# A change to a kernel

A Trainium2 kernel in raw Bass. Each change is traced through the code before it is run; then its result is given, and at the end why.

## The inputs

The reference program's inputs, by name, type and shape:

~~~text
L0_attn_x: float32 [8, 1024, 128]
L0_attn_W_in: float32 [512, 128]
L0_attn_conv_w: float32 [256, 4]
L0_attn_conv_b: float32 [256]
L0_attn_W_x: float32 [96, 256]
L0_attn_W_dt: float32 [256, 64]
L0_attn_b_dt: float32 [256]
L0_attn_A_log: float32 [256, 16]
L0_attn_Dp: float32 [256]
L0_attn_W_out: float32 [128, 256]
L0_ffn_Wqkv: float32 [384, 128]
L0_ffn_bqkv: float32 [384]
L0_ffn_Wo: float32 [128, 128]
L0_ffn_bo: float32 [128]
L0_ffn_g1: float32 [128]
L0_ffn_be1: float32 [128]
L0_ffn_g2: float32 [128]
L0_ffn_be2: float32 [128]
L0_ffn_Wg: float32 [8, 128]
L0_ffn_W1: float32 [8, 128, 512]
L0_ffn_b1: float32 [8, 512]
L0_ffn_W2: float32 [8, 512, 128]
L0_ffn_b2: float32 [8, 128]
~~~

## The kernel

This version passes the check below. Parts that the changes do not touch are left out, as marked.

~~~python
from contextlib import ExitStack
import concourse.bass as bass
from concourse import mybir
ALU = mybir.AluOpType
ACT = mybir.ActivationFunctionType
AX = mybir.AxisListType
F32 = mybir.dt.float32
BF16 = mybir.dt.bfloat16
I32 = mybir.dt.int32
P = 128
SEQS, LENGTH, D = 8, 1024, 128
DI, NST, RANK, TAPS = 256, 16, 64, 4
HEADS, HD, EXPERTS, DF = 4, 32, 8, 512
EPS = 1e-5
LINEAR_FROM = 30.0
HALF = 512
STEPS = SEQS * LENGTH // HALF
CH = DI // P
TT = HALF // P
RING = 4
CM_RING = 8
GROUPS, GT = 16, 4
BLK = 32
BLKS = P // BLK
POS = BLK // SEQS
CAP = SEQS * LENGTH + P
# ... lines 27 to 29 left out
EARLY_FOLDS = EXPERTS
# ... lines 31 to 33 left out
def mamba(nc, sem, carrier, banks, pairs, sel, ident, half_neg, x, xt, w_in_t, conv_rows, per_channel, w_x_t, w_dt_t, w_out_t, x1, c_rows, rs, late_loads, s_late,
          biases, bias_parts, biases_in, bias_chain, w, arena, front, S, v_rows):
    ctx = ExitStack()
    def sb(name, shape, dt=F32):
        return ctx.enter_context(nc.sbuf_tensor(name, shape, dt))
    with ctx:
        ps_y, ps_bx = banks[0:2], banks[2:6]
        m1, m0 = banks[6:8]
# ... lines 42 to 56 left out
        eps = sb("eps", [P, TT])
# ... lines 58 to 60 left out
        rstd = sb("rstd", [P, TT, BLK])
        xnT = sb("xnT", [P, 2, TAPS - 1 + HALF])
        dbc = sb("dbc", [P, HALF])
        sp = front["xT"].rearrange("p (c l) -> p c l", c=CH)
        def both(first, second):
            return [first.rearrange("p (a b) -> p a b", a=second.shape[1]), second[:, :, :]]
        xc = both(front["qT"], sb("xc", [P, CH, HALF]))
        xd = sb("xd", [P, CH, HALF])
        zsT = sb("zsT", [P, 2, TT, DI])
        delta = both(front["xg"], sb("delta", [P, CH, HALF]))
        u = both(front["xn"], sb("u", [P, CH, HALF]))
        uT = both(front["vs"], sb("uT", [P, TT, DI]))
# ... lines 73 to 112 left out
        s_z = sem("z_ready")
# ... lines 114 to 573 left out
        def _(act):
# ... lines 575 to 588 left out
            def t_scale(t):
                act.wait_ge(s_trstd, 2 * t + 2)
                for j in range(TT):
                    i = act.activation(yg[:, 1, j * P:(j + 1) * P], m0[:, j * P:(j + 1) * P], ACT.Copy,
                                       scale=trstd[:, j:j + 1])
# ... lines 594 to 599 left out
            def f_xc(f):
# ... lines 601 to 603 left out
                for c in range(CH):
                    act.wait_ge(s_xc_mm, 2 * f + 1 + c)
                    act.activation(xc[parity(f)][:, c, :], bank_xc(f, c)[:, :], ACT.Silu,
                                   bias=cb[:, c:c + 1]).then_inc(s_xc, 1)
# ... lines 608 to 649 left out
            def decay(g, n):
# ... lines 651 to 655 left out
                for c in range(CH):
                    e = act.activation(abuf[:, n % RING, c, :], delta[parity(g)][:, c, :], ACT.Exp,
                                       scale=aneg[:, c, n:n + 1])
                e.then_inc(s_a, 1)
            def scaled(g, n):
# ... lines 661 to 665 left out
                for j in range(TT):
                    i = act.activation(ub[:, n // 2 % 2, j, :], uT[parity(g)][:, j, :], ACT.Copy,
                                       scale=bT[:, parity(g), j, n:n + 1])
# ... lines 669 to 682 left out
            def norm_ahead(j):
# ... lines 684 to 687 left out
                for i in range(TT):
                    c = (j * TT + i) * D
                    a = act.activation(front["xn"][:, c:c + D], front["xg"][:, c:c + D], ACT.Identity,
                                       bias=front["shift"][:, i:i + 1], scale=front["rstd"][:, i:i + 1])
                a.then_inc(S["b_normed"], 1)
            def copy_k(j):
                act.wait_ge(S["kz_cleared"], 16 * (j + 1))
                act.wait_ge(S["k_projected"], j + 1)
                kz = quarters[:, j, 0:TT * HEADS * P].rearrange("p (i h k) -> p i h k", i=TT, h=HEADS)
# ... lines 697 to 708 stand in the diff
                    norm_ahead(0)
                if n == 12:
                    norm_ahead(1)
                if n == 15:
                    act.wait_ge(S["b_transposed"], 2)
                    act.wait_ge(s_delta, STEPS)
                    act.activation(front["xT"][:, HALF:2 * HALF], m1[:, :], ACT.Copy).then_inc(S["xT_copied"], 1)
                if n == 6:
                    act.wait_ge(S["b_transposed"], 1)
                    act.wait_ge(s_delta, STEPS)
                    act.activation(front["xT"][:, 0:HALF], m1[:, :], ACT.Copy).then_inc(S["xT_copied"], 1)
                if n == 8:
# ... lines 721 to 727 stand in the diff
            def step(g):
# ... lines 729 to 788 left out
        def _(dve):
# ... lines 790 to 879 left out
            def gap_of_norm():
                dve.wait_ge(s_late, 16 * len(late_loads))
                dve.tensor_tensor(w["gap"][:, :], w["norm1"][:, 1:2], w["norm1"][:, 0:1], ALU.subtract).then_inc(S["gap_chain"], 1)
                dve.wait_ge(S["gap_chain"], 1)
                dve.tensor_scalar(w["gap"][:, :], w["gap"][:, :], 1.0 / D, None, ALU.mult).then_inc(S["gap_chain"], 1)
            def fold_w1(e):
                dve.wait_ge(S["weights_summed"], e + 1)
                dve.scalar_tensor_tensor(out=w["w1"][:, e, :], in0=w["w1"][:, e, :], scalar=w["norm1"][:, 0:1],
                                         in1=ps_bx[e % 4][:, :], op0=ALU.mult, op1=ALU.add).then_inc(S["w1_folded"], 1)
            def v_ahead():
# ... lines 890 to 899 stand in the diff
                if n == 4:
# ... lines 901 to 1030 left out
                pool.tensor_tensor(front["rstd"][:, :], front["vare"][:, :], half_neg[:, :], ALU.pow).then_inc(S["b_rstd"], 1)
                pool.wait_ge(S["b_rstd"], 2 * j + 1)
                pool.tensor_tensor(front["shift"][:, :], front["nmean"][:, :], front["rstd"][:, :], ALU.mult)\
# ... lines 1034 to 1101 left out
def attention(nc, sem, carrier, banks, pairs, sel, ident, half_neg, w, shared, x1, v_rows, routed, expert_loads, sb, arena, front, S):
    ps_s, ps_p, ps_to, ps_ot = banks[0:4]
    a1 = banks[4]
    a0, a2 = banks[6:8]
# ... lines 1106 to 1111 stand in the diff
    xg, xn = (front["xg"].rearrange("p (a i d) -> p a i d", a=2, i=GT),
              front["xn"].rearrange("p (a i d) -> p a i d", a=2, i=GT))
    stat, mv, rstd, shift = (front[n] for n in ("stat", "mv", "rstd", "shift"))
# ... lines 1115 to 1120 stand in the diff
    vbd = halves[:, 2:4, 0:GT * BLKS * P].rearrange("p a (i b d) -> p a i b d", i=GT, b=BLKS)
    xb = sb("xb", [P, DEEP, GT, D])
    mx = sb("mx", [P, GT * HEADS])
    sub = sb("sub", [P, GT * HEADS, BLK])
# ... lines 1125 to 1127 left out
    rs = sb("rs", [P, GT * HEADS])
    o = sb("o", [P, GT, D])
    oT = sb("oT", [P, GT, P])
    r1 = sb("r1", [P, 2, GT, D])
# ... lines 1132 to 1138 stand in the diff
    part_of_d = sb("one_over_d", [P, 1])
    consts_l = sb("logit_constants", [P, 2, EXPERTS])
    lx = sb("logits_of_x", [P, DEEP, GT, EXPERTS])
    lsum = sb("logits_unscaled", [P, 2, GT, EXPERTS])
# ... lines 1143 to 1171 left out
    after = sb("place_after_done", [P, 1])
# ... lines 1173 to 1178 left out
    def due(s, q):
        j = (s - q) // 4
# ... lines 1181 to 1186 stand in the diff
        return [j for j in due(s, q) if j >= made]
    def sync(sp):
# ... lines 1189 to 1194 stand in the diff
                sp.sem_inc(carrier, 1)
            sp.dma_start(xg[:, j % 2, :, :].rearrange("p i d -> p (i d)"), x1_g[j]).then_inc(S[f"xg_loaded{j % 2}"], 16)
        def load_pk(j):
            if j >= DEEP:
                sp.wait_ge(S[f"rows_scattered{j % DEEP}"], 16 * GT * (j // DEEP))
                sp.sem_inc(carrier, 1)
            if j == GROUPS // 2:
                sp.wait_ge(S["x1_stored"], 16 * STEPS)
                sp.sem_inc(carrier, 1)
            for i in range(GT):
                sp.dma_start(pk[:, j % DEEP, i, D:2 * D], x1_g[j][:, :, i * D:(i + 1) * D])\
                  .then_inc(S[f"pk_x1_loaded{j % DEEP}"], 16)
        def store_v(j):
            sp.wait_ge(S["v_copied"], j + 1)
            sp.sem_inc(carrier, 1)
            if j >= 2:
# ... lines 1211 to 1216 stand in the diff
            if j < 2:
                sp.wait_ge(S["cleared"], j + 1)
# ... lines 1219 to 1237 left out
        def slot(s):
            if s == -9:
                load_x(2)
# ... lines 1241 to 1246 stand in the diff
                load_v(0)
            for j in later(s, 1, 1):
                load_v(j)
            for j in due(s, 12):
# ... lines 1251 to 1255 left out
        return slot
# ... lines 1257 to 1262 stand in the diff
                mm = pe.transpose(a0[:, i * P:(i + 1) * P], xn[:, j % 2, i, :], ident[:, :])
            mm.then_inc(S["b_transposed"], 1)
        def project_qk(j):
            pe.wait_ge(S["xT_copied"], j + 1)
# ... lines 1267 to 1276 stand in the diff
            mm.then_inc(S["v_projected"], 1)
        def scores(j):
            if j == 0:
                pe.wait_ge(S["masks_made"], 2)
            else:
                pe.wait_ge(S["max_subtracted"], j)
# ... lines 1283 to 1289 stand in the diff
                    mm = pe.matmul(ps_s[c, i * P:(i + 1) * P], qT[:, j % 2, i * P + b * BLK:i * P + (b + 1) * BLK],
                                   kz[:, j % 2, i, :, c], start=False, stop=i == GT - 1)
            mm.then_inc(S["scores"], 1)
# ... lines 1293 to 1347 left out
        def fold_gate(part):
# ... lines 1349 to 1353 left out
            pe.wait_ge(S["gap_chain"], 4)
# ... lines 1355 to 1358 left out
            pe.matmul(a2[:, 3 * EXPERTS:4 * EXPERTS], w["norm1"][:, 1:2].broadcast_to([P, P]), w["wg"][:, :],
                      start=True, stop=True)
            for i in range(GT):
# ... lines 1362 to 1367 stand in the diff
                pe.matmul(a2[:, 2 * P:2 * P + EXPERTS], ones[:, :], cum_h[:, :], start=True, stop=True).then_inc(S["table_summed"], 1)
            elif part == 1:
                pe.wait_ge(S["early_chain"], 1)
                pe.matmul(a2[:, 2 * P:2 * P + EXPERTS], ones[:, :], more[:, :], start=True, stop=True)\
# ... lines 1372 to 1379 left out
        def late_table(part):
# ... lines 1381 to 1386 left out
            else:
                left = TILES - EARLY_TILES
                pe.wait_ge(S["table_chain"], TABLE_STEPS - 1)
                for i in range(2):
                    mm = pe.transpose(a2[0:1, i * P:i * P + left], cols[0:left, i:i + 1], ident[0:left, 0:left])
                mm.then_inc(S["table_summed"], 1)
# ... lines 1393 to 1398 stand in the diff
                sum_values(j)
            for j in due(s, 10):
# ... lines 1401 to 1419 left out
            if s == 83:
# ... lines 1421 to 1426 stand in the diff
            act.activation(out[:, :], out[:, :], ACT.Exp, scale=-0.5).then_inc(s_out, 1)
        def b_root(j):
# ... lines 1429 to 1434 stand in the diff
            if j >= 1:
# ... lines 1436 to 1438 left out
        def norm1(j):
            act.wait_ge(S["r1_rstd"], 3 * j + 3)
            if j >= DEEP:
                act.wait_ge(S[f"rows_scattered{j % DEEP}"], 16 * GT * (j // DEEP))
            for i in range(GT):
                a = act.activation(pk[:, j % DEEP, i, 0:D], r1[:, j % 2, i, :], ACT.Identity, bias=shift1[:, i:i + 1],
                                   scale=rstd1[:, i:i + 1])
            a.then_inc(S["r1_normed"], 1)
        def copy_xT(j):
            act.wait_ge(S["b_transposed"], j + 1)
            if j >= 1:
                act.wait_ge(S["v_projected"], j)
            act.activation(xT[:, :], a0[:, :], ACT.Copy).then_inc(S["xT_copied"], 1)
        def copy_q(j):
# ... lines 1453 to 1465 stand in the diff
                act.wait_ge(S["probs_transposed"], j - 1)
                act.wait_ge(S["summed"], j - 1)
            act.activation(pr[:, j % 2, :, :], sub[:, :, :].rearrange("p (i h) k -> p i (h k)", h=HEADS), ACT.Exp, scale=SCALE)\
# ... lines 1469 to 1475 left out
        def copy_oT(j):
            act.wait_ge(S["o_transposed"], j + 1)
            if j >= 1:
# ... lines 1479 to 1485 stand in the diff
                exponent(j)
            for j in later(s, -4, 2):
                copy_xT(j)
            for j in due(s, 8):
                copy_oT(j)
# ... lines 1491 to 1496 stand in the diff
                r1_root(j)
            for j in due(s, 15):
                norm1(j)
        return slot
    def vector(dve):
# ... lines 1502 to 1510 left out
        def less_mean(out, mean, root, s_out, before, s_used, j):
            dve.wait_ge(s_out, before + 2)
            dve.wait_ge(s_used, j)
# ... lines 1514 to 1519 stand in the diff
        def b_stats(j):
# ... lines 1521 to 1544 stand in the diff
            dve.tensor_reduce(mx[:, :], sc, AX.X, ALU.max).then_inc(S["max_found"], 1)
# ... lines 1546 to 1548 left out
            dve.tensor_tensor(sub[:, :, :], sc, mx[:, :].unsqueeze(2).broadcast_to([P, GT * HEADS, BLK]),
                              ALU.subtract).then_inc(S["max_subtracted"], 1)
# ... lines 1551 to 1564 left out
        def residual(j):
            dve.wait_ge(S["attn_projected"], j + 1)
# ... lines 1567 to 1584 stand in the diff
                dve.wait_ge(S["r1_rstd"], 3 * j)
            stats(lambda i: r1[:, j % 2, i, :], stat1, mv1, S["r1_stats"], j)
# ... lines 1587 to 1618 left out
        def fold_gate_columns():
            scale = w["norm1"][:, 0:1]
            dve.tensor_scalar(gate[:, :], w["wg"][:, :], scale, None, ALU.mult)
            dve.memset(eps1[:, :], EPS)
            dve.memset(part_of_d[:, :], 1.0 / D).then_inc(S["gap_chain"], 1)
        def fold_gate(part):
            if part == 0:
                dve.wait_ge(S["weights_summed"], EARLY_FOLDS + 1)
                dve.tensor_tensor(w["wqk"][:, 3 * D:], gate[:, :], a2[:, 0:EXPERTS], ALU.subtract)\
                   .then_inc(S["gap_chain"], 1)
            else:
                dve.wait_ge(S["weights_summed"], EARLY_FOLDS + 2)
# ... lines 1631 to 1648 stand in the diff
            dve.memset(onesr[:, :], 1.0)
            dve.tensor_copy(region_parts[:, :], shared["split"][0:2, :])
            dve.memset(cum_h[:, :], 0.0).then_inc(S["kz_cleared"], 1)
            dve.wait_ge(S["kz_cleared"], 33)
# ... lines 1653 to 1688 left out
        def late_table(part):
# ... lines 1690 to 1719 left out
            else:
                left = TILES - EARLY_TILES
                dve.wait_ge(S["table_summed"], 6)
                dve.tensor_copy(shared["tiles"][0:1, :, EARLY_TILES:],
                                a2[0:1, 0:2 * P].rearrange("p (i t) -> p i t", i=2)[:, :, 0:left]).then_inc(chain, 1)
        def slot(s):
            if s == -9:
                fold_gate_columns()
            for j in due(s, 6):
# ... lines 1729 to 1739 stand in the diff
                r1_shift(j)
            for j in later(s, -9, 2):
# ... lines 1742 to 1744 left out
            for j in due(s, 18):
                place(j)
            for j in later(s, -11, 2):
# ... lines 1748 to 1753 stand in the diff
                clear_small()
# ... lines 1755 to 1763 left out
    def gpsimd(pool):
# ... lines 1765 to 1767 left out
        pool.affine_select(out=before[:, :], in_=before[:, :], compare_op=ALU.is_gt, fill=0.0, base=0,
                           pattern=[[1, P]], channel_multiplier=-1).then_inc(S["masks_made"], 1)
        pool.memset(padrow[:, 0:2 * D], 0.0).then_inc(S["masks_made"], 1)
        pool.tensor_copy(padrow[:, 2 * D:].bitcast(I32), shared["ids"][:, GT * GROUPS:]).then_inc(S["masks_made"], 1)
        def row(i):
            return w["rows"][:, i, :].unsqueeze(1).broadcast_to([P, GT, D])
        def norm_part(j):
            pool.wait_ge(S["b_rstd"], roots(j + 1))
# ... lines 1776 to 1790 stand in the diff
            pool.wait_ge(S["r1_rstd"], 3 * j + 2)
            if j >= 2:
                pool.wait_ge(S["one_hot"], j - 1)
            pool.tensor_tensor(lg[:, j % 2, :, :], lsum[:, j % 2, :, :],
                               rstd1[:, :].unsqueeze(2).broadcast_to([P, GT, EXPERTS]), ALU.mult).then_inc(S["lg_ready"], 1)
            pool.wait_ge(S["lg_ready"], 2 * j + 1)
            pool.tensor_tensor(lg[:, j % 2, :, :], lg[:, j % 2, :, :],
                               consts_l[:, 1:2, :].broadcast_to([P, GT, EXPERTS]), ALU.add).then_inc(S["lg_ready"], 1)
# ... lines 1799 to 1827 left out
def experts(nc, sem, banks, sel, ident, half_neg, w, shared, carrier, routed, out, sb, arena, R):
    RINGS = 8
# ... lines 1830 to 1835 left out
    rows = arena[:, :].rearrange("p (r i d) -> p r i d", r=RINGS, i=4)
    yT = sb("d_yT", [P, YT_RING, P])
    w1 = sb("w1_of_tile", [P, W1_RING, DF])
    hT = sb("hT", [P, 2, DF // P, P])
    scaled = sb("rows_scaled", [P, 4, D])
# ... lines 1841 to 1846 left out
    stat_a = sb("d_stat_a", [P, 4, 6])
# ... lines 1848 to 1858 stand in the diff
    def tiles_of(q):
        return min(4, WORK - 4 * q)
    def due(s, slot):
        q = (s - slot) // 4
        return [q] if (s - slot) % 4 == 0 and 0 <= q < QUADS else []
# ... lines 1864 to 1926 left out
    def tensor(pe):
        e = []
        def turn_y(t):
# ... lines 1930 to 1934 left out
            if t == 0:
                pe.wait_ge(R["q_copied"], GROUPS)
            else:
                pe.wait_ge(S["yT_copied"], t)
            pe.transpose(ps_yt[:, 0:P], rows[:, q % RINGS, i, 0:D], ident[:, :])\
              .then_inc(S["y_transposed"], 1)
# ... lines 1941 to 1946 stand in the diff
            pe.wait_ge(S["yT_copied"], t + 1)
# ... lines 1948 to 1952 left out
        def outward(t):
            q, i = divmod(t, 4)
# ... lines 1955 to 1961 stand in the diff
                e.extend(quad_of(0, q, mybir.EngineType.PE, EXPERTS - 1))
                if q < 3:
                    pe.wait_ge(R[("o_ready", "oT_copied", "lsum_ready")[q]], GROUPS)
                else:
                    pe.wait_ge(S["stats_a"], STATS[0] * (q - 3) + 1)
# ... lines 1967 to 1983 left out
    def scalar(act):
# ... lines 1985 to 1990 left out
        def relu(t):
            act.wait_ge(S["hidden_summed"], t + 1)
            if t >= 2:
                act.wait_ge(S["expert_summed"], t - 1)
            act.activation(hT[:, t % 2, :, :], ps_h[t % 2][:, :].rearrange("p (k t) -> p k t", t=P), ACT.Relu)\
               .then_inc(S["hidden_ready"], 1)
        def root(n, s_stats, s_out, s_used, q):
# ... lines 1998 to 2005 stand in the diff
        def norm_b(q, half):
            if half == 0:
                act.wait_ge(S["roots_b"], ROOT_STEPS[1] * (q + 1))
                if q >= 2:
                    act.wait_ge(S["res_ready"], 2 * (q - 1))
            for i in range(2 * half, min(2 * half + 2, tiles_of(q))):
                a = act.activation(z_out[:, q % 2, i, :], z[:, q % 2, i, :], ACT.Identity,
                                   bias=shift[:, i:i + 1], scale=rstd[1][:, i:i + 1])
# ... lines 2014 to 2028 left out
    def vector(dve):
# ... lines 2030 to 2046 left out
        def add_rows(q):
            n = tiles_of(q)
            dve.wait_ge(S["expert_summed"], 4 * q + n)
            dve.wait_ge(S["rows_scaled"], q + 1)
            dve.tensor_tensor(summed[:, 0:n, :], ps_f[q % 3][:, 0:n * D].rearrange("p (i d) -> p i d", i=n),
                              scaled[:, 0:n, :], ALU.add).then_inc(S["stats_a"], 1)
        def stats_a(q):
            dve.wait_ge(S["stats_a"], STATS[0] * q + 1)
            stats(lambda i: summed[:, i, :], stat_a, mv_a, S["stats_a"], STATS[0] * q + 1, S["roots_a"], 0, q)
        def centre_and_weigh(q):
# ... lines 2057 to 2063 stand in the diff
            dve.wait_ge(S["zg_ready"], q + 1)
            if q >= 2:
# ... lines 2066 to 2072 stand in the diff
            stats(lambda i: z[:, q % 2, i, :], stat_b, mv_b, S["stats_b"], STATS[1] * q, S["roots_b"], 1, q)
        def add_x1(q):
            n = tiles_of(q)
            dve.wait_ge(S["z_out_ready"], q + 1)
            if q >= 2:
                dve.wait_ge(S[f"out_scattered{q % 2}"], 64 * (q // 2))
            dve.tensor_copy(tokens[:, q % 2, 0:n], rows[:, q % RINGS, 0:n, 2 * D].bitcast(I32)).then_inc(S["res_ready"], 1)
# ... lines 2080 to 2087 stand in the diff
                add_x1(q)
            for q in due(s, 8):
# ... lines 2090 to 2098 left out
    def gpsimd(pool):
# ... lines 2100 to 2108 left out
        def scale_rows(q):
# ... lines 2110 to 2113 left out
            else:
# ... lines 2115 to 2121 stand in the diff
                scale_rows(q)
            for i in range(4):
                for q in due(s, 13 + i):
# ... lines 2125 to 2131 stand in the diff
    rs = nc.dram_tensor("rstd_rows", [STEPS, TAPS - 1 + HALF], F32, kind="Internal").ap()
    v_rows = nc.dram_tensor("v_rows", [2, GT * P, D], F32, kind="Internal").ap()
    routed = nc.dram_tensor("routed", [EXPERTS * CAP + P, ROW], F32, kind="Internal").ap()
    with ExitStack() as ctx:
        def sb(name, shape, dt=F32):
            return ctx.enter_context(nc.sbuf_tensor(name, shape, dt))
# ... lines 2138 to 2140 left out
        banks = [pairs[i // 2][:, i % 2, :] for i in range(8)]
# ... lines 2142 to 2150 stand in the diff
        idt = sb("idt", [P, ids.shape[1]], I32)
        at, shared = 0, {"ids": idt, "tiles": sb("tiles_of_experts", [1, 2, TILES], I32)}
# ... lines 2153 to 2159 stand in the diff
        w["w1"], w["gap"] = sb("w_1", [P, EXPERTS, DF]), sb("shift_less_scale", [P, 1])
        late.append((w["w1"][:, :, :], w1.rearrange("e p f -> p e f")))
        arena = sb("rows_or_blocks", [P, 8 * 4 * ROW])[:, :]
        front = {n: sb(t, [P, 2 * GT * D])[:, :] for n, t in
                 (("xg", "xg_or_delta"), ("xn", "xn_or_u"), ("vs", "vs_or_uT"), ("qT", "qT_or_xc"), ("xT", "xT_or_softplus"))}
        front.update({n: sb("b_" + n, [P, GT]) for n in ("vare", "rstd", "nmean", "shift")})
        front.update(x1t=sb("x1t", [P, GT, D]), stat=sb("b_stat", [P, GT, 6]), mv=sb("b_mv", [P, GT, 2]), mask_l=sb("mask_l", [POS, P], BF16),
                     mask_r=sb("mask_r", [POS, GT * HEADS, BLK], BF16))
# ... lines 2168 to 2175 stand in the diff
            pk_x1_loaded2 pk_x1_loaded3 route_chain one_hot carried ranks_counted
            row_ids ids_copied dest_ready rows_scattered0 rows_scattered1 rows_scattered2 rows_scattered3
            table_summed experts_loaded early_chain table_chain pad_scattered"""
        S = {n: sem("B_" + n) for n in names.split()}
        mamba(nc, sem, carrier, banks, pairs, sel, ident, half_neg, x, xt, w_in_t, conv_rows, per_channel, w_x_t, w_dt_t, w_out_t, x1, c_rows, rs, late, s_late,
              w["biases"], w["bias_parts"], biases, bias_chain, w, arena, front, S, v_rows)
        w["w2"] = sb("w_2", [P, EXPERTS, DF // P, D])
# ... lines 2183 to 2219 left out
def kernel(**inputs):
# ... lines 2221 to 2229 left out
    cols = {"order": np.tile(EXPERTS - np.arange(EXPERTS), (P, 1)),
            "region": np.tile(CAP * np.arange(EXPERTS), (P, 1)),
            "split": np.tile(np.arange(EXPERTS), (P, 1)) * np.where(p == 0, CAP - P, np.where(p == 1, P, 0))[:, None],
# ... lines 2233 to 2237 left out
    arrays = {
# ... lines 2239 to 2241 left out
        "conv_rows": a["L0_attn_conv_w"].T.reshape(-1),
        "per_channel": np.concatenate([blocks("L0_attn_" + n) for n in ("conv_b", "Dp", "A_log")], 1),
        "w_x_t": a["L0_attn_W_x"].T,
# ... lines 2245 to 2255 stand in the diff
        "w2": a["L0_ffn_W2"],
# ... lines 2257 to 2266 left out
~~~

## The check

Each version is built for the chip and then run in the instruction-level simulator with its race detector on. The run must end, and the outputs must be finite and agree with the reference within bounds. A version can fail by a data race, a semaphore race, a deadlock, NaN or inf, wrong values, a read of memory that it has not written, or a refusal by the build. The simulator fills memory that was never written with NaN and refuses most reads of bytes that still belong to an earlier tile. The race detector takes semaphore waits and drains, with what follows from them, as order. Queue order serves between TensorE's matmuls and transposes, except in the row-tile case below; on another engine it does not order a compute instruction's write after an earlier compute instruction's read, whatever the distance. It also counts as data races, when nothing orders them, two engines on one PSUM bank and 32-partition quadrant, reads included; two matmuls from different row tiles of one tiling mode into one bank and quadrant; and two Pool instructions in which different Q7 cores both read or both write the same 16 partitions, the cores being counted from each operand's start partition. A wait on an engine's compute instruction covers its earlier compute instructions. Most reads of SBUF or PSUM bytes last written under another tensor's name are refused, padding included.

## Change 1, to the kernel above

~~~diff
--- before.py
+++ after.py
@@ -697,12 +697,12 @@
                 for h in range(HEADS):
                     r = slice(h * HD, (h + 1) * HD)
                     act.activation(kz[r, :, h, :], m1[r, :].rearrange("p (w k) -> p w k", w=TT),
-                                   ACT.Identity, bias=w["bqk"][r, 1:2]).then_inc(S["k_copied"], 1)
+                                   ACT.Identity, bias=w["bqkv"][r, 1:2]).then_inc(S["k_copied"], 1)
             def copy_second_q():
                 act.wait_ge(S["q_projected"], 2)
                 act.wait_ge(s_u, STEPS - 1)
                 act.wait_ge(s_dbc, STEPS - 1)
-                act.activation(front["qT"][:, HALF:2 * HALF], m1[:, :], ACT.Identity, bias=w["bqk"][:, 0:1])\
+                act.activation(front["qT"][:, HALF:2 * HALF], m1[:, :], ACT.Identity, bias=w["bqkv"][:, 0:1])\
                    .then_inc(S["q_copied"], 1)
             def ahead(n):
                 if n == 4:
@@ -721,7 +721,7 @@
                     act.wait_ge(S["q_projected"], 1)
                     act.wait_ge(s_u, STEPS - 1)
                     act.wait_ge(s_dbc, STEPS - 1)
-                    act.activation(front["qT"][:, 0:HALF], m1[:, :], ACT.Identity, bias=w["bqk"][:, 0:1])\
+                    act.activation(front["qT"][:, 0:HALF], m1[:, :], ACT.Identity, bias=w["bqkv"][:, 0:1])\
                        .then_inc(S["q_copied"], 1)
                 if n == 10:
                     copy_k(0)
@@ -890,10 +890,7 @@
                 dve.wait_ge(S["v_projected"], 1)
                 dve.wait_ge(s_ub, (STEPS - 1) * (NST // 2))
                 dve.wait_ge(s_bx, PE_MADE * (STEPS - 1))
-                dve.tensor_tensor(front["vs"].rearrange("p (a i d) -> p a i d", a=2, i=TT)[:, 0],
-                                  m1[:, :].rearrange("p (w d) -> p w d", w=TT),
-                                  w["rows"][:, 0, :].unsqueeze(1).broadcast_to([P, TT, D]), ALU.add)\
-                   .then_inc(S["v_copied"], 1)
+                dve.tensor_copy(front["vs"][:, 0:HALF], m1[:, :]).then_inc(S["v_copied"], 1)
             def ahead(n):
                 if n == 2:
                     stats_ahead(0)
@@ -1106,6 +1103,7 @@
     o_pair, v_pair = pairs[0], pairs[2]
     WIDE = D + EXPERTS
     DEEP = 4
+    POOL_TILES = 2
     mask_l, mask_r = front["mask_l"], front["mask_r"]
     before = sb("before", [P, P], BF16)
     ones = sb("ones", [P, P], BF16)
@@ -1115,6 +1113,7 @@
     xT = front["xT"][:, 0:GT * P]
     xT_second = front["xT"][:, GT * P:2 * GT * P]
     qT = front["qT"].rearrange("p (a q) -> p a q", a=2)
+    kT = sb("kT", [P, GT * P])
     halves = arena[:, :].rearrange("p (a x) -> p a x", a=4)
     kz = halves[:, 0:2, 0:GT * HEADS * P].rearrange("p a (i h k) -> p a i h k", i=GT, h=HEADS)
     vs = front["vs"].rearrange("p (a i d) -> p a i d", a=2, i=GT)
@@ -1132,7 +1131,7 @@
     stat1 = sb("b_stat1", [P, GT, 6])
     mv1 = sb("b_mv1", [P, GT, 2])
     rstd1 = sb("b_rstd1", [P, GT])
-    eps1 = sb("b_eps", [P, 1])
+    eps1 = w["eps"] = sb("b_eps", [P, 1])
     shift1 = sb("b_shift1", [P, GT])
     gate = sb("gate_folded", [P, EXPERTS])
     gap = w["gap"]
@@ -1181,6 +1180,8 @@
         return [j] if (s - q) % 4 == 0 and 0 <= j < GROUPS else []
     def roots(groups):
         return 2 * min(groups, 2) + 3 * max(groups - 2, 0)
+    def k_copies(groups):
+        return HEADS * min(groups, 2) + max(groups - 2, 0)
     def wide(pair):
         return pair[:, :, 0:2 * WIDE].rearrange("p h (i d) -> p h i d", i=2)
     def later(s, q, made):
@@ -1189,6 +1190,9 @@
         def load_x(j):
             if j >= 2:
                 sp.wait_ge(S["b_normed"], j - 1)
+                sp.sem_inc(carrier, 1)
+            if j >= 4:
+                sp.wait_ge(S["xn_by_pool"], j - 3)
                 sp.sem_inc(carrier, 1)
             if j == GROUPS // 2:
                 sp.wait_ge(S["x1_stored"], 16 * STEPS)
@@ -1211,6 +1215,15 @@
                 sp.wait_ge(S[f"vbd_loaded{j % 2}"], 16 * HEADS * (j // 2))
                 sp.sem_inc(carrier, 1)
             sp.dma_start(v_rows[j % 2].rearrange("(i p) d -> p i d", p=P), vs[:, j % 2, :, :]).then_inc(S["v_stored"], 16)
+        def place_k(j):
+            sp.wait_ge(S["k_copied"], k_copies(j + 1))
+            sp.sem_inc(carrier, 1)
+            sp.wait_ge(S["scores"], j - 1)
+            sp.sem_inc(carrier, 1)
+            for h in range(HEADS):
+                r = slice(h * HD, (h + 1) * HD)
+                sp.dma_start(kz[r, j % 2, :, h, :], kT[r, :].rearrange("p (w k) -> p w k", w=GT))\
+                  .then_inc(S["k_placed"], 16)
         def load_v(j):
             sp.wait_ge(S["v_stored"], 16 * (j + 1))
             sp.sem_inc(carrier, 1)
@@ -1241,6 +1254,8 @@
                 load_x(3)
             for j in later(s, -13, 4):
                 load_x(j)
+            for j in later(s, -2, 2):
+                place_k(j)
             for j in later(s, 0, 1):
                 store_v(j)
             if s == -9:
@@ -1257,6 +1272,8 @@
     def tensor(pe):
         def turn_x(j):
             pe.wait_ge(S["b_normed"], j + 1)
+            if j >= 2:
+                pe.wait_ge(S["xn_by_pool"], j - 1)
             if j >= 1:
                 pe.wait_ge(S["q_copied"], j)
             for i in range(GT):
@@ -1267,10 +1284,13 @@
             pe.matmul(a0[:, :], w["wqk"][:, 0:D], xT[:, :], start=True, stop=True).then_inc(S["q_projected"], 1)
             if j >= 1:
                 pe.wait_ge(S["lx_ready"], j)
+                pe.wait_ge(S["v_copied"], j)
             pe.matmul(a1[:, :], w["wqk"][:, D:2 * D], xT[:, :], start=True, stop=True).then_inc(S["k_projected"], 1)
         def project_v(j):
-            pe.wait_ge(S["k_copied"], HEADS * (j + 1))
+            pe.wait_ge(S["k_copied"], k_copies(j + 1))
             pe.wait_ge(S["lx_ready"], j)
+            if j >= 2:
+                pe.wait_ge(S["v_copied"], j)
             for i in range(GT):
                 mm = pe.matmul(wide(v_pair)[:, i // 2, i % 2, :], (xT_second if j == 1 else xT)[:, i * P:(i + 1) * P], w["wqk"][:, 2 * D:],
                                start=True, stop=True)
@@ -1283,7 +1303,10 @@
             if j >= 3:
                 pe.wait_ge(S["lsum_ready"], j - 2)
             pe.matmul(ps_s[:, :], mask_l[:, :], mask_r[:, :, :], start=True, stop=False)
-            pe.wait_ge(S["k_copied"], HEADS * (j + 1))
+            if j < 2:
+                pe.wait_ge(S["k_copied"], k_copies(j + 1))
+            else:
+                pe.wait_ge(S["k_placed"], 16 * HEADS * (j - 1))
             for i in range(GT):
                 for b in range(BLKS):
                     c = slice(b * BLK, (b + 1) * BLK)
@@ -1362,6 +1385,10 @@
                 mm = pe.matmul(wide(v_pair)[:, i // 2, i % 2, D:], xT[:, i * P:(i + 1) * P], centred,
                                start=True, stop=True)
             mm.then_inc(S["weights_summed"], 1)
+        def project_value_bias():
+            pe.wait_ge(S["gap_chain"], 6)
+            pe.matmul(a2[:, P:P + WIDE], w["bqkv"][:, 2:3].broadcast_to([P, P]), w["wo"][:, :], start=True, stop=True)\
+              .then_inc(S["weights_summed"], 1)
         def early_table(part):
             if part == 0:
                 pe.wait_ge(S["carried"], 2 * EARLY_GROUPS)
@@ -1393,6 +1420,8 @@
         def slot(s):
             if s in (-5, -4):
                 fold_gate(s + 5)
+            if s == -3:
+                project_value_bias()
             for j in due(s, 0):
                 scores(j)
             for j in due(s, 5):
@@ -1421,6 +1450,15 @@
                 late_table(2)
         return slot
     def scalar(act):
+        def b_norm(j):
+            act.wait_ge(S["b_rstd"], roots(j + 1))
+            if j >= 2:
+                act.wait_ge(S["b_transposed"], j - 1)
+                act.wait_ge(S["xb_ready"], j - 1)
+            for i in range(POOL_TILES, GT):
+                a = act.activation(xn[:, j % 2, i, :], xg[:, j % 2, i, :], ACT.Identity,
+                                   bias=shift[:, i:i + 1], scale=rstd[:, i:i + 1])
+            a.then_inc(S["b_normed"], 1)
         def root(out, var, s_out, before):
             act.activation(out[:, :], var, ACT.Ln, bias=eps1[:, 0:1]).then_inc(s_out, 1)
             act.wait_ge(s_out, before + 1)
@@ -1429,6 +1467,8 @@
             act.wait_ge(S["b_stats"], 2 * j + 2)
             act.wait_ge(S["gap_chain"], 3)
             act.wait_ge(S["b_normed"], j)
+            if j >= 3:
+                act.wait_ge(S["xn_by_pool"], j - 2)
             root(rstd, mv[:, :, 1], S["b_rstd"], roots(j))
         def r1_root(j):
             act.wait_ge(S["r1_stats"], 2 * j + 2)
@@ -1453,13 +1493,12 @@
             act.wait_ge(S["q_projected"], j + 1)
             if j >= 2:
                 act.wait_ge(S["scores"], j - 1)
-            act.activation(qT[:, j % 2, :], a0[:, :], ACT.Identity, bias=w["bqk"][:, 0:1]).then_inc(S["q_copied"], 1)
+            act.activation(qT[:, j % 2, :], a0[:, :], ACT.Identity, bias=w["bqkv"][:, 0:1]).then_inc(S["q_copied"], 1)
         def copy_k(j):
             act.wait_ge(S["k_projected"], j + 1)
-            for h in range(HEADS):
-                r = slice(h * HD, (h + 1) * HD)
-                act.activation(kz[r, j % 2, :, h, :], a1[r, :].rearrange("p (w k) -> p w k", w=GT),
-                               ACT.Identity, bias=w["bqk"][r, 1:2]).then_inc(S["k_copied"], 1)
+            if j >= 3:
+                act.wait_ge(S["k_placed"], 16 * HEADS * (j - 2))
+            act.activation(kT[:, :], a1[:, :], ACT.Identity, bias=w["bqkv"][:, 1:2]).then_inc(S["k_copied"], 1)
         def exponent(j):
             act.wait_ge(S["max_subtracted"], j + 1)
             if j >= 2:
@@ -1479,7 +1518,15 @@
                 act.wait_ge(S["attn_projected"], j)
             act.activation(oT[:, :, :], ps_ot[:, :].rearrange("p (i q) -> p i q", i=GT), ACT.Copy)\
                .then_inc(S["oT_copied"], 1)
+        def copy_v(j):
+            act.wait_ge(S["v_projected"], j + 1)
+            if j >= 2:
+                act.wait_ge(S["v_stored"], 16 * (j - 1))
+            act.activation(vs[:, j % 2, :, :].rearrange("p (h i) d -> p h i d", h=2), wide(v_pair)[:, :, :, 0:D], ACT.Copy)\
+               .then_inc(S["v_copied"], 1)
         def slot(s):
+            for j in later(s, -1, 1):
+                copy_v(j)
             for j in due(s, 4):
                 copy_pT(j)
             for j in due(s, 2):
@@ -1491,6 +1538,8 @@
             for j in later(s, -3, 2):
                 copy_q(j)
                 copy_k(j)
+            for j in later(s, -6, 2):
+                b_norm(j)
             for j in later(s, -10, 2):
                 b_root(j)
             for j in due(s, 12):
@@ -1514,6 +1563,8 @@
             dve.scalar_tensor_tensor(out=out[:, :], in0=mean, scalar=-1.0, in1=root[:, :],
                                      op0=ALU.mult, op1=ALU.mult).then_inc(s_out, 1)
         def b_shift(j):
+            if j >= 3:
+                dve.wait_ge(S["xn_by_pool"], j - 2)
             less_mean(shift, mv[:, :, 0], rstd, S["b_rstd"], roots(j), S["b_normed"], j)
         def r1_shift(j):
             less_mean(shift1, mv1[:, :, 0], rstd1, S["r1_rstd"], 3 * j, S["r1_normed"], j)
@@ -1521,24 +1572,17 @@
             dve.wait_ge(S[f"xg_loaded{j % 2}"], 16 * (j // 2 + 1))
             dve.wait_ge(S["b_rstd"], roots(j))
             stats(lambda i: xg[:, j % 2, i, :], stat, mv, S["b_stats"], j)
-        def copy_v(j):
-            dve.wait_ge(S["v_projected"], j + 1)
-            if j >= 2:
-                dve.wait_ge(S["v_stored"], 16 * (j - 1))
-            for h in range(2):
-                i = dve.tensor_tensor(vs[:, j % 2, 2 * h:2 * h + 2, :], wide(v_pair)[:, h, :, 0:D],
-                                      w["rows"][:, 0, :].unsqueeze(1).broadcast_to([P, 2, D]), ALU.add)
-            i.then_inc(S["v_copied"], 1)
         def logits_of_x(j):
             if j == 0:
                 dve.wait_ge(S["weights_summed"], EARLY_FOLDS + 2)
-                dve.wait_ge(S["gap_chain"], 6)
+                dve.wait_ge(S["gap_chain"], 8)
+            else:
+                dve.wait_ge(S["v_copied"], j + 1)
             if j >= DEEP:
                 dve.wait_ge(S["lsum_ready"], j - DEEP + 1)
-            for h in range(2):
-                i = dve.tensor_tensor(lx[:, j % DEEP, 2 * h:2 * h + 2, :], wide(v_pair)[:, h, :, D:],
-                                      consts_l[:, 0:1, :].broadcast_to([P, 2, EXPERTS]), ALU.add)
-            i.then_inc(S["lx_ready"], 1)
+            dve.tensor_tensor(lx[:, j % DEEP, :, :].rearrange("p (h i) e -> p h i e", h=2), wide(v_pair)[:, :, :, D:],
+                              consts_l[:, 0:1, :].unsqueeze(1).broadcast_to([P, 2, 2, EXPERTS]), ALU.add)\
+               .then_inc(S["lx_ready"], 1)
         def less_max(j):
             sc = ps_s[:, :].rearrange("p (h k) -> p h k", k=BLK)
             dve.wait_ge(S["scores"], j + 1)
@@ -1567,18 +1611,16 @@
             dve.wait_ge(S["xb_ready"], j + 1)
             if j >= 2:
                 dve.wait_ge(S["r1_normed"], j - 1)
-            for h in range(2):
-                i = dve.tensor_tensor(r1[:, j % 2, 2 * h:2 * h + 2, :], wide(o_pair)[:, h, :, 0:D],
-                                      xb[:, j % DEEP, 2 * h:2 * h + 2, :], ALU.add)
-            i.then_inc(S["r1_ready"], 1)
+            dve.tensor_tensor(r1[:, j % 2, :, :].rearrange("p (h i) d -> p h i d", h=2), wide(o_pair)[:, :, :, 0:D],
+                              xb[:, j % DEEP, :, :].rearrange("p (h i) d -> p h i d", h=2), ALU.add)\
+               .then_inc(S["r1_ready"], 1)
         def logits_of_o(j):
             dve.wait_ge(S["lx_ready"], j + 1)
             if j >= 2:
                 dve.wait_ge(S["lg_ready"], 2 * (j - 2) + 1)
-            for h in range(2):
-                i = dve.tensor_tensor(lsum[:, j % 2, 2 * h:2 * h + 2, :], wide(o_pair)[:, h, :, D:],
-                                      lx[:, j % DEEP, 2 * h:2 * h + 2, :], ALU.add)
-            i.then_inc(S["lsum_ready"], 1)
+            dve.tensor_tensor(lsum[:, j % 2, :, :].rearrange("p (h i) e -> p h i e", h=2), wide(o_pair)[:, :, :, D:],
+                              lx[:, j % DEEP, :, :].rearrange("p (h i) e -> p h i e", h=2), ALU.add)\
+               .then_inc(S["lsum_ready"], 1)
         def r1_stats(j):
             dve.wait_ge(S["r1_ready"], j + 1)
             if j >= 1:
@@ -1631,18 +1673,24 @@
                 dve.tensor_copy(w["wo"][:, D:], a2[:, EXPERTS:2 * EXPERTS]).then_inc(S["gap_chain"], 1)
                 dve.tensor_copy(consts_l[:, :, :], a2[:, 2 * EXPERTS:4 * EXPERTS].rearrange("p (i e) -> p i e", i=2))\
                    .then_inc(S["gap_chain"], 1)
-                logits_of_x(0)
+        def add_value_bias():
+            dve.wait_ge(S["gap_chain"], 6)
+            dve.wait_ge(S["weights_summed"], EARLY_FOLDS + 3)
+            dve.tensor_tensor(w["rows"][:, 0, :], w["rows"][:, 0, :], a2[:, P:P + D], ALU.add)\
+               .then_inc(S["gap_chain"], 1)
+            dve.tensor_tensor(consts_l[:, 0, :], consts_l[:, 0, :], a2[:, P + D:P + WIDE], ALU.add)\
+               .then_inc(S["gap_chain"], 1)
         def split_second_biases():
             chain, parts, second = S["gap_chain"], w["bias_parts"][:, DF:], w["biases"][:, DF:]
-            dve.tensor_tensor(second, second, w["rows"][0:EXPERTS, 3, :], ALU.add).then_inc(chain, 1)
-            dve.wait_ge(chain, 7)
+            dve.tensor_tensor(second, second, w["rows"][0:EXPERTS, 2, :], ALU.add).then_inc(chain, 1)
+            dve.wait_ge(chain, 9)
             dve.tensor_copy(parts[0:EXPERTS, :], second).then_inc(chain, 1)
-            dve.wait_ge(chain, 8)
+            dve.wait_ge(chain, 10)
             dve.tensor_tensor(bres[:, :], second, parts[0:EXPERTS, :], ALU.subtract).then_inc(chain, 1)
-            dve.wait_ge(chain, 9)
+            dve.wait_ge(chain, 11)
             dve.tensor_copy(bmid[:, :], bres[:, :]).then_inc(chain, 1)
             dve.tensor_copy(parts[32:32 + EXPERTS, :], bres[:, :]).then_inc(chain, 1)
-            dve.wait_ge(chain, 11)
+            dve.wait_ge(chain, 13)
             dve.tensor_tensor(parts[64:64 + EXPERTS, :], bres[:, :], bmid[:, :], ALU.subtract).then_inc(chain, 1)
         def clear_small():
             dve.memset(done[:, EXPERTS:], 0.0)
@@ -1729,11 +1777,11 @@
                 norm_o(j)
             for j in due(s, 1):
                 less_max(j)
+            for j in due(s, 11):
+                residual(j)
             for j in later(s, -1, 1):
-                copy_v(j)
                 logits_of_x(j)
             for j in due(s, 11):
-                residual(j)
                 logits_of_o(j)
                 r1_stats(j)
             for j in due(s, 13):
@@ -1748,6 +1796,9 @@
                 b_stats(j)
             if s in (-5, -4):
                 fold_gate(s + 5)
+            if s == -3:
+                add_value_bias()
+                logits_of_x(0)
             if s == 11:
                 split_second_biases()
             if s == 9:
@@ -1776,15 +1827,19 @@
             pool.wait_ge(S["b_transposed"], j - 1)
             pool.wait_ge(S["xb_ready"], j - 1)
             pool.sem_inc(carrier, 1)
-            for i in range(GT):
+            for i in range(POOL_TILES):
                 a = pool.tensor_scalar(xn[:, j % 2, i, :], xg[:, j % 2, i, :], rstd[:, i:i + 1], shift[:, i:i + 1],
                                        ALU.mult, ALU.add)
-            a.then_inc(S["b_normed"], 1)
+            a.then_inc(S["xn_by_pool"], 1)
         def with_bias(j):
             pool.wait_ge(S["b_normed"], j + 1)
+            if j == 0:
+                pool.wait_ge(S["gap_chain"], 7)
+            if j >= 2:
+                pool.wait_ge(S["xn_by_pool"], j - 1)
             if j >= DEEP:
                 pool.wait_ge(S["r1_ready"], j - DEEP + 1)
-            pool.tensor_tensor(xb[:, j % DEEP, :, :], xn[:, j % 2, :, :], row(1), ALU.add)\
+            pool.tensor_tensor(xb[:, j % DEEP, :, :], xn[:, j % 2, :, :], row(0), ALU.add)\
                 .then_inc(S["xb_ready"], 1)
         def scale_logits(j):
             pool.wait_ge(S["lsum_ready"], j + 1)
@@ -1848,11 +1903,11 @@
     mv_a = sb("d_mv_a", [P, 4, 2])
     stat_b = sb("d_stat_b", [P, 4, 6])
     mv_b = sb("d_mv_b", [P, 4, 2])
-    eps = sb("d_eps", [P, 1])
+    eps = w["eps"]
     rstd = [sb(f"d_rstd_{c}", [P, 4]) for c in "ab"]
     shift = sb("d_shift_b", [P, 4])
     names = """w1_loaded0 w1_loaded1 w1_loaded2 w1_loaded3 y_transposed yT_copied hidden_summed
-        hidden_ready expert_summed eps_set rows_scaled stats_a stats_b roots_a roots_b zg_ready z_ready z_out_ready
+        hidden_ready expert_summed rows_scaled stats_a stats_b roots_a roots_b zg_ready z_ready z_out_ready
         res_ready out_scattered0 out_scattered1"""
     S = {n: sem("D_" + n) for n in names.split()}
     s_rows = [sem(f"D_rows_loaded{i}") for i in range(4)]
@@ -1941,6 +1996,7 @@
         def hidden(t):
             if t == 0:
                 pe.wait_ge(R["lx_ready"], GROUPS)
+                pe.wait_ge(R["v_copied"], GROUPS)
             if t >= 2:
                 pe.wait_ge(S["hidden_ready"], t - 1)
             pe.wait_ge(S[f"w1_loaded{t % W1_RING}"], 16 * (t // W1_RING + 2))
@@ -1955,7 +2011,7 @@
             if t == 0:
                 pe.wait_ge(R["early_chain"], EARLY_STEPS)
                 pe.wait_ge(R["experts_loaded"], 16)
-                pe.wait_ge(R["gap_chain"], 12)
+                pe.wait_ge(R["gap_chain"], 14)
             if t == EARLY_TILES:
                 pe.wait_ge(R["table_chain"], TABLE_STEPS)
             if i == 0:
@@ -1998,8 +2054,6 @@
             act.wait_ge(s_stats, STATS[n] * (q + 1))
             if q >= 1:
                 act.wait_ge(s_used, q)
-            if q == 0:
-                act.wait_ge(S["eps_set"], 1)
             act.activation(rstd[n][:, :], (mv_a, mv_b)[n][:, :, 1], ACT.Ln, bias=eps[:, 0:1]).then_inc(s_out, 1)
             act.wait_ge(s_out, ROOT_STEPS[n] * q + 1)
             act.activation(rstd[n][:, :], rstd[n][:, :], ACT.Exp, scale=-0.5).then_inc(s_out, 1)
@@ -2057,7 +2111,7 @@
             dve.wait_ge(S["stats_a"], STATS[0] * (q + 1))
             for i in range(tiles_of(q)):
                 b = dve.scalar_tensor_tensor(out=zg[:, i, :], in0=summed[:, i, :], scalar=mv_a[:, i, 0:1],
-                                             in1=w["rows"][:, 4, :], op0=ALU.subtract, op1=ALU.mult)
+                                             in1=w["rows"][:, 3, :], op0=ALU.subtract, op1=ALU.mult)
             b.then_inc(S["zg_ready"], 1)
         def scale_and_shift(q):
             dve.wait_ge(S["roots_a"], ROOT_STEPS[0] * (q + 1))
@@ -2066,7 +2120,7 @@
                 dve.wait_ge(S["z_out_ready"], q - 1)
             for i in range(tiles_of(q)):
                 b = dve.scalar_tensor_tensor(out=z[:, q % 2, i, :], in0=zg[:, i, :], scalar=rstd[0][:, i:i + 1],
-                                             in1=w["rows"][:, 5, :], op0=ALU.mult, op1=ALU.add)
+                                             in1=w["rows"][:, 4, :], op0=ALU.mult, op1=ALU.add)
             b.then_inc(S["z_ready"], 1)
         def stats_b(q):
             dve.wait_ge(S["z_ready"], q + 1)
@@ -2080,8 +2134,6 @@
             dve.tensor_tensor(res[:, q % 2, 0:n, :], z_out[:, q % 2, 0:n, :], rows[:, q % RINGS, 0:n, D:2 * D], ALU.add)\
                .then_inc(S["res_ready"], 1)
         def slot(s):
-            if s == -4:
-                dve.memset(eps[:, :], EPS).then_inc(S["eps_set"], 1)
             for q in due(s, 11):
                 less_mean(q)
             for q in due(s, 13):
@@ -2115,7 +2167,7 @@
                 pool.wait_ge(s_rows[q % 4], 16 * sum(tiles_of(r) for r in range(q % 4 or 4, q + 1, 4)))
                 pool.wait_ge(S["stats_a"], STATS[0] * (q - 1) + 1)
             pool.tensor_tensor(scaled[:, 0:n, :], rows[:, q % RINGS, 0:n, 0:D],
-                               w["rows"][:, 2, :].unsqueeze(1).broadcast_to([P, n, D]), ALU.mult)\
+                               w["rows"][:, 1, :].unsqueeze(1).broadcast_to([P, n, D]), ALU.mult)\
                 .then_inc(S["rows_scaled"], 1)
         def slot(s):
             for q in due(s, 3):
@@ -2125,7 +2177,7 @@
                     scatter(q, i)
         return slot
     return sync, tensor, scalar, vector, gpsimd
-def build(nc, x, xt, w_in_t, conv_rows, per_channel, w_x_t, w_dt_t, w_out_t, wqkv_t, bqk, wo_t, wo_rows, wg_t, rows, biases, norm1, w1, w2,
+def build(nc, x, xt, w_in_t, conv_rows, per_channel, w_x_t, w_dt_t, w_out_t, wqkv_t, bqkv, wo_t, wo_rows, wg_t, rows, biases, norm1, w1, w2,
           consts, ids, out):
     x1 = nc.dram_tensor("x1_rows", [SEQS * LENGTH, D], F32, kind="Internal").ap()
     c_rows = nc.dram_tensor("c_rows", [2, NST, HALF], F32, kind="Internal").ap()
@@ -2142,9 +2194,9 @@
         sel = sb("sel", [96, EXPERTS, P], BF16)
         ident = sb("ident", [P, P])
         half_neg = sb("half_neg", [P, 4])
-        w = {"wqk": sb("w_qkv", [P, 3 * D + EXPERTS]), "bqk": sb("b_qk", [P, 2]), "wo": sb("w_o", [P, D + EXPERTS]),
+        w = {"wqk": sb("w_qkv", [P, 3 * D + EXPERTS]), "bqkv": sb("b_qkv", [P, 3]), "wo": sb("w_o", [P, D + EXPERTS]),
              "wo_rows": sb("w_o_rows", [P, D]),
-             "wg": sb("w_g", [P, EXPERTS]), "rows": sb("row_params", [P, 6, D]),
+             "wg": sb("w_g", [P, EXPERTS]), "rows": sb("row_params", [P, 5, D]),
              "biases": sb("biases", [EXPERTS, DF + D]), "bias_parts": sb("bias_parts", [96, DF + D], BF16),
              "norm1": sb("norm1_cols", [P, 3])}
         table = sb("table", [P, consts.shape[1]])
@@ -2153,7 +2205,7 @@
         for name, n in TABLE:
             shared[name] = table[:, at:at + n]
             at += n
-        late = [(w["wqk"][:, 0:3 * D], wqkv_t), (w["bqk"][:, :], bqk), (w["wo"][:, 0:D], wo_t), (w["wo_rows"][:, :], wo_rows), (w["wg"][:, :], wg_t),
+        late = [(w["wqk"][:, 0:3 * D], wqkv_t), (w["bqkv"][:, :], bqkv), (w["wo"][:, 0:D], wo_t), (w["wo_rows"][:, :], wo_rows), (w["wg"][:, :], wg_t),
                 (w["rows"][:, :, :].rearrange("p i d -> p (i d)"), rows.partition_broadcast(P)),
                 (table[:, :], consts), (idt[:, :], ids),
                 (w["norm1"][:, :], norm1)]
@@ -2168,8 +2220,8 @@
         carrier = sem("waits_carried")
         s_late = sem("late_weights_loaded")
         bias_chain = sem("biases_split")
-        names = """masks_cleared masks_made cleared kz_cleared x1_stored xg_loaded0 xg_loaded1 b_stats b_variance b_rstd b_normed
-            b_transposed xT_copied q_projected k_projected q_copied k_copied v_projected v_copied v_stored vbd_loaded0 vbd_loaded1
+        names = """masks_cleared masks_made cleared kz_cleared x1_stored xg_loaded0 xg_loaded1 b_stats b_variance b_rstd b_normed xn_by_pool
+            b_transposed xT_copied q_projected k_projected q_copied k_copied k_placed v_projected v_copied v_stored vbd_loaded0 vbd_loaded1
             xb_ready gap_chain weights_summed w1_folded scores max_found max_subtracted probs_ready probs_transposed pT_copied values_summed summed sums_inverted
             o_ready o_transposed oT_copied
             attn_projected r1_ready r1_stats r1_rstd lx_ready lsum_ready lg_ready r1_normed pk_x1_loaded0 pk_x1_loaded1
@@ -2245,11 +2297,11 @@
         "w_dt_t": np.concatenate([a["L0_attn_W_dt"].T, a["L0_attn_b_dt"][None]], 0),
         "w_out_t": a["L0_attn_W_out"].T,
         "wqkv_t": a["L0_ffn_Wqkv"].T,
-        "bqk": a["L0_ffn_bqkv"][0:2 * D].reshape(2, D).T,
+        "bqkv": a["L0_ffn_bqkv"].reshape(3, D).T,
         "wo_t": a["L0_ffn_Wo"].T,
         "wo_rows": a["L0_ffn_Wo"],
         "wg_t": a["L0_ffn_Wg"].T,
-        "rows": np.concatenate([a["L0_ffn_bqkv"][2 * D:]] + [a["L0_ffn_" + n] for n in ("bo", "g1", "be1", "g2", "be2")]),
+        "rows": np.concatenate([a["L0_ffn_" + n] for n in ("bo", "g1", "be1", "g2", "be2")]),
         "biases": np.concatenate([a["L0_ffn_b1"], a["L0_ffn_b2"]], 1),
         "norm1": np.stack([a["L0_ffn_g1"], a["L0_ffn_be1"], a["L0_ffn_bo"]], 1),
         "w1": a["L0_ffn_W1"],
~~~

### Trace

1. The hunks, in order.
- Mamba `copy_k`, `copy_second_q`, `ahead`: bias operand becomes `w["bqkv"]`, columns 0 and 1.
- `v_ahead`: add of a row becomes `tensor_copy` of m1 into `front["vs"][:, 0:HALF]`.
- Attention set-up: `POOL_TILES`, `kT`, `eps1 = w["eps"]`, `k_copies`.
- `load_x`, `place_k` on SP: semaphores `xn_by_pool`, `k_placed`.
- PE: `turn_x`, `project_qk`, `project_v`, `scores` waits; `project_value_bias` into a2.
- ACT: `b_norm`, `b_root`, `copy_k` to `kT`, `copy_v`.
- DVE: `b_shift`, `logits_of_x`, `residual`, `logits_of_o` merged; `add_value_bias`; `gap_chain` renumbered; slot order.
- Pool: `norm_part` halves, `with_bias` uses `row(0)`.
- Experts: shared eps, row indices, `v_copied` and `gap_chain` waits.
- Build and inputs: `bqkv` [P,3], rows 6 to 5, names.

2. Is the value bias still added correctly? v loses its bias. `project_value_bias` takes lhsT `w["bqkv"][:, 2:3]` broadcast to [128,128] and rhs `w["wo"]` [128,136], so every output row is bv times the columns of wo. Softmax weights sum to one, so the constant enters both the projection and the gate columns. `add_value_bias` adds the first 128 to row 0 (bo) and the last 8 to `consts_l[:, 0]`, which `lx` adds and `lsum` inherits. Host `reshape(3, D).T` puts q, k, v in columns 0, 1, 2. The algebra closes.

3. Row indices. Old order: bv, bo, g1, be1, g2, be2. New: bo, g1, be1, g2, be2. `with_bias` uses 0, `scale_rows` 1, `split_second_biases` 2, `centre_and_weigh` 3, `scale_and_shift` 4. Each is shifted by exactly one.

4. `gap_chain` count. `gap_of_norm` gives 2, `fold_gate_columns` 3, part 0 gives 4, part 1 gives 5 and 6. `add_value_bias` gives 7 (rows) and 8 (consts). `split_second_biases` gives 9, 10, 11, then 12 and 13, then 14, with waits at 9, 10, 11, 13. `outward` waits 14. `logits_of_x(0)` waits 8, so it sees the new consts; Pool `with_bias(0)` waits 7, so it sees the new row. All increments are DVE's. Counts agree.

5. Does a2 conflict? PE waits `gap_chain` 6, after both DVE reads of a2 in part 1. That also covers the write of `w["wo"][:, D:]`, and the late loads through `gap_of_norm`'s `s_late` wait. The output, columns 128 to 263, fits one bank. `weights_summed` reaches EARLY_FOLDS+3, the value `add_value_bias` waits for. The following logits work orders later PE users: `project_v(1)` waits `lx_ready` 1, issued by DVE after both reads. Closed.

6. Is slot -3 reachable? `fold_gate` runs at -5 and -4, `project_value_bias` and `add_value_bias` at -3. DVE's `later` work at s=-3 is `b_stats(2)` (its q of -11 gives j=2), which needs `xg_loaded0` and `b_rstd` 4, both from early work. Pool, blocked in `with_bias(0)`, is not awaited by the printed lines of that chain. No cycle.

7. Split normalisation. `norm_ahead` gives `b_normed` 2 for groups 0 and 1. For j>=2 ACT writes tiles 2, 3 and increments `b_normed` to j+1; Pool writes tiles 0, 1 and increments `xn_by_pool` to j-1. `turn_x(2)` waits 3 and 1; `turn_x(15)` waits 16 and 14. `with_bias(j)` waits the same pair. Slot reuse: `b_norm(2)` waits `b_transposed` 1 and `xb_ready` 1, as Pool does. `load_x(4)` waits `b_normed` 3 and `xn_by_pool` 1, both group 2. Next `b_root(3)` and `b_shift(3)` wait `xn_by_pool` 1, so rstd and shift are free of Pool's reads; `b_normed` 3 frees them of ACT's. ACT order at s=2 is `b_norm(2)`, then `b_root(3)`: no self-block. Closed.

8. `kT`. `copy_k` fills all 512 columns, incrementing once: `k_copies(3)` = 8+1 = 9, `k_copies(16)` = 22. Place(2) waits 9 and `scores` 1, freeing kz slot 0. Four DMAs give 64. `scores(2)` waits 64, `scores(15)` waits 64*14 = 896. `copy_k(3)` waits `k_placed` 64 before overwriting `kT`, so batches never overlap on the semaphore and every wait is for a full total. Destination `kz[r, j%2, :, h, :]` is 32 partitions from dim 0, then steps inside the row; source rows match (4 by 128). The zero quadrants of kz are untouched. `copy_k(2)` at s=5, `place_k(2)` at 6, `scores(2)` at 8.

9. Bank 4 is both a1 and half of `v_pair`. Is there an overlap? `project_qk(j)` waits `lx_ready` j and `v_copied` j, i.e. both readers of group j-1. `project_v(j)` waits `k_copies(j+1)`, so ACT has finished a1. ACT `copy_v(j)` and DVE `logits_of_x(j)` read the same banks, and the Trainium skill's PSUM page makes read against read on one bank and quadrant a collision. `else: dve.wait_ge(S["v_copied"], j + 1)` separates them. Group 0's v was in m1, and its logits in `v_pair` are read before `lx_ready` 1.

10. `v_copied` has two incrementers: DVE once, then ACT. Can ACT's arrive first? `copy_v(1)` waits `v_projected` 2, which follows PE's wait on `lx_ready` 1, issued by DVE after `v_ahead`. Ordered. The store slot is guarded by `v_stored`: `copy_v(2)` waits 16, group 0's store.

11. Does ACT block at s=3 in `copy_v(1)`? PE's `project_v(1)` needs `k_copied` 8 (done ahead) and `lx_ready` 1. Later, `copy_v(2)` at s=7 needs `project_v(2)`, which needs `copy_k(2)` at s=5 and `v_copied` 2 from s=3. Moving `residual(0)` before `logits_of_x(3)` at s=11 needs `attn_projected` 1. `project_qk(4)`, which needs `lx_ready` 4, waits the xT copy at ACT slot 12, later than that. PE's exact slot for the projection is left out.

12. Merged operands. `wide(...)[:, :, :, 0:D]` has three free dims with steps 512, 136, 1, and crosses two banks; the Trainium skill's advanced page says one instruction may read several PSUM banks, and its Vector operand page gives tensor-tensor three 3-D patterns. Only one input is from PSUM in each. `consts_l[:, 0:1, :].unsqueeze(1)` broadcasts to [P,2,2,8], matching. Shapes and ports close.

13. Shared eps: DVE writes `b_eps` before `gap_chain` 3, ACT waits 3 in `b_root`, and the experts' root runs on the same ACT engine afterwards. The tensor keeps its name; `eps_set` goes with its only printed wait. The scope of the two `sb` calls is left out.

14. Space: `kT` adds 2048 bytes per partition and rows drop 512; the total cannot be formed from what is printed.

15. Experts overwriting the arena: kz DMAs all finished before `scores(15)`, through `k_placed` 896. `hidden(0)` adds `v_copied` GROUPS for the bank.

16. No fault stands. The riskiest new access is ACT's read of `v_pair` beside DVE's and PE's use of banks 4 and 5, closed by `dve.wait_ge(S["v_copied"], j + 1)` and PE's `pe.wait_ge(S["v_copied"], j)`. What remains is left-out slot order and SBUF room. The forecast is a pass.

Verdict before the run: it passes the check (chance of passing: 83 in 100).

### Result

The version passed the check. It also gave the right result on a Trainium2 chip.

## Why change 1 passed

A near version failed with a data race:

~~~text
PsumBankConflict: PSUM bank conflict (core 0): Activation READ(bank_pair2) and the earlier DVE READ(bank_pair2) both use PSUM bank 4, partitions 0-31, and nothing orders them: the earlier instruction is DVE instruction #838 and engine Activation is only synchronized with DVE instructions through #837.
Prior Instruction I-21233 : DVE TensorTensor wait:S[B_v_projected]>=2 out=[dt.float32@logits_of_x_set+32:[[128, 128], [1, 32]]] in=[dt.float32@bank_pair2_set+128:[[1024, 128], [512, 2], [136, 2], [1, 8]], dt.float32@logit_constants_set:[[16, 128], [0, 2], [0, 2], [1, 8]]] op=AluOpType.add  update:S[B_lx_ready]++1
[cut]
~~~

From that version to this one:

~~~diff
--- before.py
+++ after.py
@@ -1578,5 +1578,5 @@
                 dve.wait_ge(S["gap_chain"], 8)
             else:
-                dve.wait_ge(S["v_projected"], j + 1)
+                dve.wait_ge(S["v_copied"], j + 1)
             if j >= DEEP:
                 dve.wait_ge(S["lsum_ready"], j - DEEP + 1)
@@ -1778,8 +1778,9 @@
             for j in due(s, 1):
                 less_max(j)
+            for j in due(s, 11):
+                residual(j)
             for j in later(s, -1, 1):
                 logits_of_x(j)
             for j in due(s, 11):
-                residual(j)
                 logits_of_o(j)
                 r1_stats(j)
~~~

The easiest place to break was `v_pair`, PSUM banks 4 and 5. ACT's new `copy_v` reads columns `0:D` while DVE's `logits_of_x` reads columns `D:` of the same banks. The PSUM skill page states the deciding rule: two engines reading one bank and quadrant collide, disjoint columns included. The message enforces it as well.

Here `dve.wait_ge(S["v_copied"], j + 1)` orders each DVE read after ACT's. ACT increments that semaphore on `copy_v` itself, so the wait means the read is complete. Group 0 needs no such wait: its v comes from `m1`. PE then waits for both `lx_ready` and `v_copied` before it rewrites the banks.

The near version waited there only on `v_projected`. Both readers were then released by the same PE increment. Its message shows DVE #838 with `S[B_v_projected]>=2`, output at +32 and PSUM input steps 512, 136, 1, which is `logits_of_x(1)`. The Activation instruction is cut from the message. By the code it is `copy_v(1)`: ACT's later reads of bank 4, from `copy_k(2)` on, follow PE's wait on `lx_ready` 2. The second hunk moves `residual`, which first runs at s=11, and so does not touch this pair at s=3. Bank 4, partitions 0-31 had two readers and no order.

The trace in hindsight. Step 9 decided it: it names read against read on banks 4 and 5 and quotes the line the near version lacked. Recounted and correct: `gap_chain` 14, `k_copies(16)` 22, `k_placed` 896, a2 columns 128 to 263, `v_copied` 16. Step 11 left PE's projection slot open, step 13 the scope of `sb`, step 14 the space total; the pass settles these for the build and simulator. The correct chip result is a separate observation.

To carry over. When one of two reads of one PSUM bank and quadrant moves to another engine, check that the two readers are ordered against each other, for example by a wait: a shared wait on the producer alone leaves them free to collide, even on disjoint columns.
